# A change to a kernel

A Trainium2 kernel in raw Bass. Each change is traced through the code before it is run; then its result is given, and at the end why.

## The inputs

From the reference program:

~~~python
kernel_name = 'mk_xattn_seq_d4_seqx_r4_8c0454'
~~~

The reference program's inputs, by name, type and shape:

~~~text
x: float32 [32, 256, 256]
ctx_1024: float32 [32, 120, 256]
mask_SxS_ik1: int32 [256, 256]
mask_BxSxS2_bk1: bool [32, 256, 120]
L0_xattn_ln1_g: float32 [256]
L0_xattn_ln1_b: float32 [256]
L0_xattn_ln2_g: float32 [256]
L0_xattn_ln2_b: float32 [256]
L0_xattn_W_attn: float32 [256, 768]
L0_xattn_b_attn: float32 [768]
L0_xattn_W_aproj: float32 [256, 256]
L0_xattn_b_aproj: float32 [256]
L0_xattn_Wq: float32 [256, 256]
L0_xattn_bq: float32 [256]
L0_xattn_Wk: float32 [256, 256]
L0_xattn_bk: float32 [256]
L0_xattn_Wv: float32 [256, 256]
L0_xattn_bv: float32 [256]
L0_xattn_Wcproj: float32 [256, 256]
L0_xattn_bcproj: float32 [256]
L0_xattn_W_fc: float32 [256, 1024]
L0_xattn_b_fc: float32 [1024]
L0_xattn_W_mproj: float32 [1024, 256]
L0_xattn_b_mproj: float32 [256]
L1_xattn_q_w: float32 [256, 256]
L1_xattn_q_b: float32 [256]
L1_xattn_k_w: float32 [256, 256]
L1_xattn_k_b: float32 [256]
L1_xattn_v_w: float32 [256, 256]
L1_xattn_v_b: float32 [256]
L1_xattn_o_w: float32 [256, 256]
L1_xattn_o_b: float32 [256]
L1_xattn_cq_w: float32 [256, 256]
L1_xattn_cq_b: float32 [256]
L1_xattn_ck_w: float32 [256, 256]
L1_xattn_ck_b: float32 [256]
L1_xattn_cv_w: float32 [256, 256]
L1_xattn_cv_b: float32 [256]
L1_xattn_co_w: float32 [256, 256]
L1_xattn_co_b: float32 [256]
L1_xattn_lin1_w: float32 [256, 1024]
L1_xattn_lin1_b: float32 [1024]
L1_xattn_lin2_w: float32 [1024, 256]
L1_xattn_lin2_b: float32 [256]
L1_xattn_ln1_g: float32 [256]
L1_xattn_ln1_b: float32 [256]
L1_xattn_ln2_g: float32 [256]
L1_xattn_ln2_b: float32 [256]
L1_xattn_ln3_g: float32 [256]
L1_xattn_ln3_b: float32 [256]
L2_xattn_wq: float32 [256, 256]
L2_xattn_wk: float32 [256, 256]
L2_xattn_wv: float32 [256, 256]
L2_xattn_wo: float32 [256, 256]
L2_xattn_gamma: float32 [256]
L2_xattn_beta: float32 [256]
L3_xattn_w_q: float32 [256, 1024]
L3_xattn_w_k: float32 [256, 1024]
L3_xattn_w_v: float32 [256, 1024]
L3_xattn_w_fc: float32 [1024, 256]
L3_xattn_ln_gamma: float32 [256]
L3_xattn_ln_beta: float32 [256]
~~~

## The kernel

This version passes the check below. Parts that the changes do not touch are left out, as marked.

~~~python
from contextlib import ExitStack
import concourse.bass as bass
from concourse import mybir
ALU = mybir.AluOpType
ACT = mybir.ActivationFunctionType
AX_X = mybir.AxisListType.X
F32 = mybir.dt.float32
BF16 = mybir.dt.bfloat16
U8 = mybir.dt.uint8
I32 = mybir.dt.int32
P = 128
NB, T, C = 32, 256, 256
S2 = 120
H = 16
D = C // H
D3 = 64
FF = 4 * C
QT = T // P
FT = C // P
HG = 4
G = H // HG
FT3 = H * D3 // P
PARTS = 3
Q_SLOTS = (0, 0, 0, 1, 2, 1)
K_SLOTS = (2, 1, 0, 0, 0, 1)
SLOTS = len(Q_SLOTS)
KS = SLOTS * D
BIG = 2.0 ** 100
GELU_A = 0.044715
GELU_C = (2.0 / 3.141592653589793) ** 0.5
UNROLL = 4
FIRST = 8
LISTS = {
    "l0": {
        "PE": """
            scores_exp.own.11/2/3 scores_exp.own.10/2/2 probs_v.own.0/2/5 scores_exp.own.8/2/1 probs_v.own.1/2
            scores_exp.own.9/2/0 scores_exp.other.1/3/3 scores_exp.other.4/3/1 scores_exp.other.7/3/7 scores_exp.other.3/3/2
            scores_exp.other.5/3/6 scores_exp.other.0/3/5 project_v.other.0/2/3 scores_exp.other.2/3/1 scores_exp.other.6/3/6
            probs_v.other.0/3/5 scores_exp.own.15/2/2 probs_v.other.2/3/6 probs_v.other.1/3 scores_exp.own.14/2/1
            scores_exp.own.12/2/0 probs_v.other.3/3 scores_exp.own.13/2/5 probs_v.own.2/2/7 heads_q.other.0/3/1
            heads_q.other.1/3/6 probs_v.own.3/2 norm.0.0/1/0 heads_t.other.0/3/1 heads_q.own.0/2/2 heads_q.own.1/2/6
# ... lines 42 to 185 left out
def slots_of(part, slots):
    at = [n for n, x in enumerate(slots) if x == part]
    return slice(at[0], at[-1] + 1, at[1] - at[0] if len(at) > 1 else 1)
def stack_place(h):
    return h % (H // FT) * FT + h // (H // FT)
class Att:
    def __init__(self, kind, q, k, v, o, v_bias=None, masked=None, res="xb", slots=8):
        self.kind, self.masked, self.res, self.slots = kind, masked, res, slots
        self.q, self.k, self.v, self.o, self.v_bias = q, k, v, o, v_bias
        self.cross = kind == "cross"
        self.nk = S2 if self.cross else T
        self.scale = float(D) ** -0.5
    def max_jobs(self):
        jobs = []
        for t in range(QT):
            nk = P if self.kind == "causal" and t == 0 else self.nk
            n = 4 if nk <= P else 2
            for h in range(0, H, n):
                jobs.append((t, list(range(h, h + n)), nk))
        return jobs
    def exp_heads(self, j):
        n = 2 if self.cross else 1
        return list(range(j * n, j * n + n))
    def exp_count(self):
        return H // len(self.exp_heads(0))
class Step:
    def __init__(self, text):
        name, lag, *bank = text.split("/")
        kind, key, j = name.split(".")
        self.tag = (kind, key, int(j))
        self.lag, self.bank = int(lag), int(bank[0]) if bank else None
class Turn:
    def __init__(self, off, var=None):
        self.off, self.var = off, var
class Count:
    def __init__(self, sem, made, step=1):
        self.sem, self.step = sem, step
        self.at = {u.tag: i for i, u in enumerate(made)}
        self.lags = [u.lag for u in made]
        assert len(self.at) == len(made)
    def exact(self, turn, i):
        n = 0
        for j, lag in enumerate(self.lags):
            last = turn if j <= i else turn - 1
            n += max(0, min(last, NB - 1 + lag) - lag + 1)
        return self.step * n
    def latest_first(self, tags):
        return sorted(tags, key=lambda t: -self.lags[self.at[t]] * len(self.lags) - self.at[t])
    def steady(self, turn, i):
        return self.step * (len(self.lags) * turn + i + 1 - sum(self.lags))
class Where:
    def __init__(self):
        self.turn, self.lag, self.seen, self.now = None, 0, {}, set()
    def begin(self, turn):
        self.turn, self.seen = turn, {}
    def runs(self, u):
        self.lag, self.now = u.lag, set()
        if self.turn.var is not None:
            return True
        return 0 <= self.turn.off - u.lag < NB
    def _turn_of(self, count, tag, age):
        return self.turn.off - self.lag - age + count.lags[count.at[tag]]
    def new(self, count, tag, age=0):
        if self.turn.var is None and not 0 <= self.turn.off - self.lag - age < NB:
            return False
        at = self._turn_of(count, tag, age) * len(count.lags) + count.at[tag]
        if self.seen.get(id(count), -1 << 30) >= at:
            return False
        self.seen[id(count)] = at
        self.twice = id(count) in self.now
        self.now.add(id(count))
        return True
    def value(self, count, tag, age=0):
        t, i = self._turn_of(count, tag, age), count.at[tag]
        if self.turn.var is None:
            return count.exact(t, i)
        for first in (FIRST, NB - UNROLL):
            assert count.exact(first + t, i) == count.steady(first + t, i) > 0
        per = UNROLL * count.step * len(count.lags)
        return self.turn.var * per + count.steady(t, i)
    def element(self, ap):
        e = self.turn.off - self.lag
        if self.turn.var is None:
            return ap[e]
        axes = " ".join("abcde"[:len(ap.shape) - 1])
        return ap.rearrange(f"(i u) {axes} -> i u {axes}", u=UNROLL)[self.turn.var + e // UNROLL, e % UNROLL]
    def every(self, eng, body, lags):
        for t in range(FIRST):
            body(Turn(t))
        with eng.Fori(FIRST // UNROLL, NB // UNROLL) as var:
            for k in range(UNROLL):
                body(Turn(k, var))
        for t in range(NB, NB + lags):
            body(Turn(t))
def run_pass(nc, name, res, act):
    wide = "three" in res
    plan = {e: [Step(x) for x in text.split()] for e, text in LISTS[name].items()}
    lags = max(u.lag for us in plan.values() for u in us)
    atts = res["atts"]
    norms = res["norms"]
    holders = {b: [u for u in plan["PE"] if u.bank == b] for b in range(8)}
    bank_of = {u.tag: u.bank for u in plan["PE"]}
    with ExitStack() as ctx:
        def sb(n, shape, dt=F32):
            return ctx.enter_context(nc.sbuf_tensor(f"{name}_{n}", shape, dt))
        def sem(n):
            return ctx.enter_context(nc.semaphore(f"{name}_{n}"))
        def each(keys, n, shape, dt=F32):
            return {k: sb(f"{n}_{k}", shape, dt) for k in keys}
        x_in = sb("x_in", [P, QT, C])
# ... lines 296 to 310 left out
        q32 = {k: ot_raw[k][:, 0:2, :] for k in atts}
        k32 = {k: ot_raw[k][:, 2:4, 0:a.nk] for k, a in atts.items()}
        v_aug = {k: sb(f"v_aug_{k}", [P, 1 if a.cross else QT, H, 32]) for k, a in atts.items()}
        probs = {k: sb(f"probs_{k}", [P, a.slots, 512]) for k, a in atts.items()}
        mx = each(atts, "mx", [P, QT, H])
        nmf = each(atts, "nmf", [P, QT, H])
        nm_parts = each(atts, "nm_parts", [P, QT, PARTS, H], BF16)
        nm_t = each(atts, "nm_t", [PARTS * H, T], BF16)
        rec = each(atts, "rec", [P, QT, H])
        ctx_q = each(atts, "ctx_q", [P, QT, C])
        ctx_t = each(atts, "ctx_t", [P, FT, T])
        if wide:
            m_in = sb("m_in", [P, QT, S2], U8)
            m_rows = sb("m_rows", [P, QT, S2], BF16)
            m_cols = sb("m_cols", [S2, T], BF16)
            q3 = sb("q3", [P, FT3, T])
            kmask3 = sb("kmask3", [P, H, S2])
            v3 = sb("v3", [S2, H * D3])
            probs3 = sb("probs3", [P, 4, HG, S2])
# ... lines 330 to 339 left out
        banks = [ctx.enter_context(nc.psum_tensor(f"{name}_bank{i}", [P, 512], F32)) for i in range(8)]
        def counts(n, engine, kinds, key=None, step=1):
            return Count(sem(n), [u for u in plan[engine] if u.tag[0] in kinds and key in (None, u.tag[1])], step)
        a_full = counts("a_full", "PE", ("context", "norm", "turn", "project_q", "project_k", "project_q3", "project_k3",
# ... lines 344 to 348 left out
        d_done = counts("d_done", "DVE", ("mask", "project_v", "project_v3", "scores_max", "negate_t", "heads_q", "project_out",
                                          "ff_out", "project_out3"))
# ... lines 351 to 360 left out
        mask_ready = counts("mask_ready", "DVE", ("mask_rows",))
# ... lines 362 to 379 left out
        def settle(eng):
            eng.sem_inc(settled, 1)
        def latest(count, kind, key, n):
            return count.latest_first([(kind, key, i) for i in range(n)])[0]
        def last_exp(key):
            return latest(a_full, "scores_exp", key, atts[key].exp_count())
        def input_of(x):
            return (ct, ("context", "c", 0)) if x == "c" else (ht[x], ("turn" if x in res["turned"] else "norm", x, 0))
        @block.sync
        def _(sp):
# ... lines 390 to 396 left out
            def body(turn):
                w.begin(turn)
                for u in plan["SP"]:
                    if not w.runs(u):
                        continue
                    kind, key, j = u.tag
                    if kind == "load_x":
                        for count, tag in res["x_users"]({"a_full": a_full, "xb": xb_ready, "xhat": xhat_ready, "d_done": d_done}):
                            if w.new(count, tag, 1):
                                sp.wait_ge(count.sem, w.value(count, tag, 1))
                                settle(sp)
                        sp.dma_start(x_in[:, :, :], w.element(res["x"])).then_inc(x_loaded.sem, 16)
                    elif kind == "load_c":
                        if w.new(a_full, ("context", "c", 0), 1):
                            sp.wait_ge(a_full.sem, w.value(a_full, ("context", "c", 0), 1))
                            settle(sp)
                        sp.dma_start(c_in[:, :], w.element(res["ctx"])).then_inc(c_loaded.sem, 16)
                    elif kind == "load_m":
                        if w.new(mask_ready, ("mask_rows", "m", 0), 1):
                            sp.wait_ge(mask_ready.sem, w.value(mask_ready, ("mask_rows", "m", 0), 1))
                            settle(sp)
                        sp.dma_start(m_in[:, :, :], w.element(res["mask"])).then_inc(m_loaded.sem, 16)
                    elif kind in ("spill_q", "spill_k"):
                        x = kind[-1]
                        nt = T if x == "q" else atts[key].nk
                        if w.new(stacked[x, key], ("stack_" + x, key, 0), 1):
                            sp.wait_ge(stacked[x, key].sem, w.value(stacked[x, key], ("stack_" + x, key, 0), 1))
                            settle(sp)
                        ready, made = ((hi_ready, "split_hi_"), (mid_ready, "split_mid_"), (lo_ready, "split_lo_"))[j]
                        if w.new(ready, (made + x, key, 0)):
                            sp.wait_ge(ready.sem, w.value(ready, (made + x, key, 0)))
                            settle(sp)
                        src = (q_parts if x == "q" else k_parts)[key]
                        where = slots_of(j, Q_SLOTS if x == "q" else K_SLOTS)
                        dst = res["scratch"][x, key][where, :, :].rearrange("n p t -> p n t")
                        sp.dma_start(dst, src[:, j, None, :].broadcast_to((P, dst.shape[1], FT * nt))).then_inc(spilled[x, key].sem, 16)
                    elif kind in ("stack_q", "stack_k"):
                        x = kind[-1]
                        if w.new(a_full, last_exp(key), 1):
                            sp.wait_ge(a_full.sem, w.value(a_full, last_exp(key), 1))
                            settle(sp)
                        tag = latest(spilled[x, key], "spill_" + x, key, PARTS)
                        if w.new(spilled[x, key], tag):
                            sp.wait_ge(spilled[x, key].sem, w.value(spilled[x, key], tag))
                            settle(sp)
                        runs = res["scratch"][x, key].rearrange("n (d h) t -> (n d) h t", d=D)
                        stack = (qstack if x == "q" else kstack)[key]
                        sp.dma_start(stack[0:KS, :, :].rearrange("p (h f) t -> p h (f t)", f=FT), runs).then_inc(stacked[x, key].sem, 16)
                    elif kind == "nm_rows":
                        if w.new(d_done, ("negate_t", key, 0)):
                            sp.wait_ge(d_done.sem, w.value(d_done, ("negate_t", key, 0)))
                            settle(sp)
                        sp.dma_start(qstack[key][KS:KS + PARTS, :, :], nm_t[key][:, :]).then_inc(nm_rows[key].sem, 16)
                    elif kind == "store":
                        count, tag, src = res["last"]
                        count = {"xb": xb_ready, "d_done": d_done}[count]
                        if w.new(count, tag):
                            sp.wait_ge(count.sem, w.value(count, tag))
                            settle(sp)
                        sp.dma_start(w.element(res["out"]), {"xb": xb, "xn": xn}[src[0]][src[1]][:, :, :]).then_inc(stored.sem, 16)
            w.every(sp, body, lags)
            sp.wait_ge(stored.sem, NB * 16)
        @block.gpsimd
        def _(g):
            w = Where()
            k = 0
            for t, v in res["fill"]:
                nc.gpsimd.memset(t, v).then_inc(setup_g, 1)
                k += 1
            for key in atts:
# ... lines 467 to 480 left out
            for dst, x, y in res["add"]:
                nc.gpsimd.tensor_tensor(dst, x, y, ALU.add).then_inc(setup_g, 1)
                k += 1
            g.wait_ge(setup_g, k)
            assert k == res["n_setup_g"], k
            def body(turn):
                w.begin(turn)
                for u in plan["POOL"]:
                    if not w.runs(u):
                        continue
                    kind, key, j = u.tag
                    if kind == "stats":
                        if w.new(moments_ready, u.tag):
                            g.wait_ge(moments_ready.sem, w.value(moments_ready, u.tag))
                        settle(g)
                        nc.gpsimd.tensor_scalar(veps[key][:, :], meanvar[key][:, :, 1], norms[key]["eps"], None,
                                                ALU.add).then_inc(veps_ready.sem, 1)
                        if w.new(xhat_ready, ("norm", key, 0), 1):
                            g.wait_ge(xhat_ready.sem, w.value(xhat_ready, ("norm", key, 0), 1))
                        if w.new(veps_ready, u.tag):
                            g.wait_ge(veps_ready.sem, w.value(veps_ready, u.tag))
                        nc.gpsimd.tensor_tensor(rstd[key][:, :], veps[key][:, :], res["half"][:, 0:QT], ALU.pow).then_inc(rstd_ready.sem, 1)
                    elif kind == "xb":
                        how, src, made, mul, add, after = res["xb"][key]
                        if after[0] == "stored":
                            if w.new(stored, ("store", "x", 0), 1):
                                g.wait_ge(stored.sem, w.value(stored, ("store", "x", 0), 1))
                        else:
                            if w.new(d_done, after, 1):
                                g.wait_ge(d_done.sem, w.value(d_done, after, 1))
                        if how == "add":
                            if src == "x_in":
                                x = x_in
                                if w.new(x_loaded, made):
                                    g.wait_ge(x_loaded.sem, w.value(x_loaded, made))
                            else:
                                x = xn[src]
                                if w.new(d_done, made):
                                    g.wait_ge(d_done.sem, w.value(d_done, made))
                            settle(g)
                            nc.gpsimd.tensor_tensor(xb[key][:, :, :], x[:, :, :], add[:, None, :].broadcast_to((P, QT, C)),
                                                    ALU.add).then_inc(xb_ready.sem, 1)
                        else:
                            if w.new(xhat_ready, made):
                                g.wait_ge(xhat_ready.sem, w.value(xhat_ready, made))
                            settle(g)
                            nc.gpsimd.tensor_tensor(xb[key][:, :, :], xh[src][:, :, :], mul[:, None, :].broadcast_to((P, QT, C)),
                                                    ALU.mult).then_inc(xb_half.sem, 1)
                            if w.new(xb_half, u.tag):
                                g.wait_ge(xb_half.sem, w.value(xb_half, u.tag))
                            nc.gpsimd.tensor_tensor(xb[key][:, :, :], xb[key][:, :, :], add[:, None, :].broadcast_to((P, QT, C)),
                                                    ALU.add).then_inc(xb_ready.sem, 1)
                    elif kind in ("split_lo_q", "split_lo_k"):
                        x = kind[-1]
                        x32, parts = (q32[key], q_parts[key]) if x == "q" else (k32[key], k_parts[key])
                        if w.new(spilled[x, key], ("spill_" + x, key, 2), 1):
                            g.wait_ge(spilled[x, key].sem, w.value(spilled[x, key], ("spill_" + x, key, 2), 1))
                        if w.new(mid_ready, ("split_mid_" + x, key, 0)):
                            g.wait_ge(mid_ready.sem, w.value(mid_ready, ("split_mid_" + x, key, 0)))
                        settle(g)
                        f3 = [parts[:, i, :].rearrange("p (f t) -> p f t", f=FT) for i in range(PARTS)]
                        nc.gpsimd.tensor_tensor(f3[2], x32, f3[1], ALU.subtract).then_inc(lo_ready.sem, 1)
            w.every(g, body, lags)
        @block.scalar
        def _(act_e):
            w = Where()
            act_e.wait_ge(setup_dma, 16 * res["n_setup"])
            act_e.wait_ge(setup_g, res["n_setup_g"])
            act_e.wait_ge(setup_v, res["n_setup_v"])
            def copy(out, in_, scale=1.0):
                return nc.scalar.activation(out, in_, ACT.Copy, scale=scale)
            def affine(out, in_, scale, bias):
                return nc.scalar.activation(out, in_, ACT.Identity, scale=scale, bias=bias)
            def halves(ap):
                return ap.rearrange("p (f t) -> p f t", f=2)
            def body(turn):
                w.begin(turn)
                for u in plan["ACT"]:
# ... lines 559 to 561 left out
                    if kind == "context":
                        if w.new(a_full, u.tag):
                            act_e.wait_ge(a_full.sem, w.value(a_full, u.tag))
                        for count, tag in res["ct_users"](a_full, d_full):
                            if w.new(count, tag, 1):
                                if w.twice:
                                    settle(act_e)
                                act_e.wait_ge(count.sem, w.value(count, tag, 1))
                        copy(ct[:, :, :], banks[bank_of[u.tag]][:, 0:FT * S2].rearrange("p (f t) -> p f t", f=FT)).then_inc(a_done.sem, 1)
                    elif kind in ("norm", "turn"):
                        if w.new(a_full, u.tag):
# ... lines 573 to 659 left out
                    elif kind == "project_q3":
                        if w.new(a_full, u.tag):
                            act_e.wait_ge(a_full.sem, w.value(a_full, u.tag))
                        for tag in a_full.latest_first([("scores3", "three", QT * j + t) for t in range(QT)]):
                            if w.new(a_full, tag, 1):
                                if w.twice:
                                    settle(act_e)
                                act_e.wait_ge(a_full.sem, w.value(a_full, tag, 1))
                        copy(q3[:, 2 * j:2 * j + 2, :], halves(banks[bank_of[u.tag]][:, :]), -float(D3) ** -0.5).then_inc(a_done.sem, 1)
                    elif kind == "project_k3":
                        if w.new(a_full, u.tag):
# ... lines 671 to 681 left out
                    elif kind == "scores3":
# ... lines 683 to 685 left out
                        if w.new(a_full, ("turn3", key, user), age):
                            if w.twice:
                                settle(act_e)
                            act_e.wait_ge(a_full.sem, w.value(a_full, ("turn3", key, user), age))
                        bank = banks[bank_of[u.tag]]
                        for n in range(HG):
# ... lines 692 to 695 left out
                    elif kind == "turn3":
# ... lines 697 to 700 left out
                        if w.new(a_full, ("probs_v3", key, user), age):
                            if w.twice:
                                settle(act_e)
                            act_e.wait_ge(a_full.sem, w.value(a_full, ("probs_v3", key, user), age))
                        copy(probs_t3[:, half % 2, :, t * P:(t + 1) * P],
                             banks[bank_of[u.tag]][0:S2, :].rearrange("p (h t) -> p h t", h=HG)).then_inc(a_done.sem, 1)
                    elif kind == "probs_v3":
                        if w.new(a_full, u.tag):
                            act_e.wait_ge(a_full.sem, w.value(a_full, u.tag))
                        if w.new(d_full, ("project_out3", key, j), 1):
                            act_e.wait_ge(d_full.sem, w.value(d_full, ("project_out3", key, j), 1))
                        copy(ot3[:, 2 * j:2 * j + 2, :], halves(banks[bank_of[u.tag]][:, :])).then_inc(a_done.sem, 1)
            w.every(act_e, body, lags)
        @block.vector
        def _(dve):
            w = Where()
            dve.wait_ge(setup_dma, 16 * res["n_setup"])
            dve.wait_ge(setup_g, res["n_setup_g"])
            v = nc.vector
            k = 0
            for ins in res["dve_setup"](v):
                ins.then_inc(setup_v, 1)
# ... lines 723 to 725 left out
            def body(turn):
                w.begin(turn)
                for u in plan["DVE"]:
# ... lines 729 to 765 left out
                    elif kind == "mask_rows":
                        if w.new(m_loaded, ("load_m", "m", 0)):
                            dve.wait_ge(m_loaded.sem, w.value(m_loaded, ("load_m", "m", 0)))
                        if w.new(d_full, latest(d_full, "scores_max", "two", 8), 1):
                            dve.wait_ge(d_full.sem, w.value(d_full, latest(d_full, "scores_max", "two", 8), 1))
                        v.tensor_scalar(m_rows[:, :, :], m_in[:, :, :], 0.0, -BIG, ALU.not_equal, ALU.mult).then_inc(mask_ready.sem, 1)
                    elif kind == "mask":
                        if w.new(d_full, u.tag):
                            dve.wait_ge(d_full.sem, w.value(d_full, u.tag))
                        if w.new(a_full, last_exp("two"), 1):
                            dve.wait_ge(a_full.sem, w.value(a_full, last_exp("two"), 1))
                        v.tensor_copy(m_cols[:, :], banks[bank_of[u.tag]][0:S2, 0:T // 2].bitcast(BF16)).then_inc(d_done.sem, 1)
                    elif kind in ("split_hi_q", "split_hi_k", "split_rest_q", "split_rest_k", "split_mid_q", "split_mid_k"):
                        x = kind[-1]
# ... lines 780 to 812 left out
                    elif kind == "project_v3":
                        if w.new(d_full, u.tag):
                            dve.wait_ge(d_full.sem, w.value(d_full, u.tag))
                        for tag in a_full.latest_first([("probs_v3", "three", i) for i in range(2 * j, 2 * j + 2)]):
                            if w.new(a_full, tag, 1):
                                if w.twice:
                                    settle(dve)
                                dve.wait_ge(a_full.sem, w.value(a_full, tag, 1))
                        v.tensor_copy(v3[:, 512 * j:512 * j + 512], banks[bank_of[u.tag]][0:S2, :]).then_inc(d_done.sem, 1)
                    elif kind == "scores_max":
                        t, heads, nk = atts[key].max_jobs()[j]
                        if w.new(d_full, u.tag):
                            dve.wait_ge(d_full.sem, w.value(d_full, u.tag))
                        first = stack_place(heads[0])
                        v.tensor_reduce(mx[key][:, t, first:first + FT * len(heads) - FT + 1:FT],
                                        banks[bank_of[u.tag]][:, 0:len(heads) * nk].rearrange("p (h k) -> p h k", k=nk),
                                        AX_X, ALU.max).then_inc(d_done.sem, 1)
                    elif kind == "negate":
                        lim = 2.0 ** 90 if atts[key].masked == "each" else 3.0e38
                        pt, f = nm_parts[key], nmf[key][:, :, :]
                        if j == 0:
                            tag = latest(d_done, "scores_max", key, len(atts[key].max_jobs()))
                            if w.new(d_done, tag):
                                dve.wait_ge(d_done.sem, w.value(d_done, tag))
                        else:
                            if w.new(negate_step, ("negate", key, j - 1)):
# ... lines 839 to 852 left out
                    elif kind == "negate_t":
                        if w.new(d_full, u.tag):
                            dve.wait_ge(d_full.sem, w.value(d_full, u.tag))
                        if w.new(nm_rows[key], ("nm_rows", key, 0), 1):
                            dve.wait_ge(nm_rows[key].sem, w.value(nm_rows[key], ("nm_rows", key, 0), 1))
                        v.tensor_copy(nm_t[key][:, :], banks[bank_of[u.tag]][0:PARTS * H, 0:T // 2].bitcast(BF16)).then_inc(d_done.sem, 1)
                    elif kind == "heads_rec":
                        if w.new(d_full, ("heads_q", key, j)):
# ... lines 861 to 863 left out
                    elif kind == "heads_q":
# ... lines 865 to 869 left out
                        v.tensor_tensor(ctx_q[key][:, j, :].rearrange("p (h d) -> p h d", d=D), by_head[:, :, 0:D],
                                        rec[key][:, j, :, None].broadcast_to((P, H, D)), ALU.mult).then_inc(d_done.sem, 1)
                    elif kind in ("project_out", "project_out3", "ff_out"):
                        how, src, made, dst, users = res["sum_of"][key]
# ... lines 874 to 895 left out
                    elif kind == "ff_in":
                        if w.new(a_done, u.tag):
                            dve.wait_ge(a_done.sem, w.value(a_done, u.tag))
                        x, sq = ff_x[:, j % 2], ff_u[:, j % 2]
                        v.scalar_tensor_tensor(sq, sq, 1.0, x, ALU.add, ALU.mult).then_inc(poly_ready.sem, 1)
                    elif kind == "ff_mid":
                        if w.new(tanh_ready, u.tag):
# ... lines 903 to 907 left out
                    elif kind == "scores3":
# ... lines 909 to 913 left out
                        v.tensor_reduce(negmax3[:, j % QT, h:h + HG], banks[bank_of[u.tag]][:, 0:HG * S2].rearrange("p (h k) -> p h k", k=S2),
                                        AX_X, ALU.min).then_inc(negmax3_ready.sem, 1)
                    elif kind == "turn3_rec":
                        if w.new(a_done, ("scores3", key, j)):
                            dve.wait_ge(a_done.sem, w.value(a_done, ("scores3", key, j)))
                        v.reciprocal(rec3[:, j, :], den3[:, j, :]).then_inc(recip3_ready.sem, 1)
                    elif kind == "turn3":
                        if w.new(recip3_ready, ("turn3_rec", key, j)):
                            dve.wait_ge(recip3_ready.sem, w.value(recip3_ready, ("turn3_rec", key, j)))
                        p3 = probs3[:, j % 4, :, :]
                        v.tensor_tensor(p3, p3, rec3[:, j, :, None].broadcast_to((P, HG, S2)), ALU.mult).then_inc(normed3_ready.sem, 1)
            w.every(dve, body, lags)
        @block.tensor
        def _(pe):
            w = Where()
            pe.wait_ge(setup_dma, 16 * res["n_setup"])
            pe.wait_ge(setup_g, res["n_setup_g"])
            pe.wait_ge(setup_v, res["n_setup_v"])
            ident, identb = res["ident"], res["identb"]
            def mm(out, lhsT, rhs, first):
                return nc.tensor.matmul(out, lhsT, rhs, start=first, stop=True, skip_group_check=True)
            def take(u):
                same = holders[u.bank]
                at = same.index(u) - 1
                while w.turn.var is None and at >= -len(same) * (lags + 1):
                    if 0 <= w.turn.off + at // len(same) - same[at % len(same)].lag < NB:
                        break
                    at -= 1
                before, turns = same[at % len(same)], -(at // len(same))
                kind, key, j = before.tag
                age = before.lag + turns - u.lag
                if before.tag in a_done.at or kind == "probs_v":
                    tag = (kind, key, j // 2) if kind == "probs_v" else before.tag
                    if w.new(a_done, tag, age):
                        if w.twice:
                            settle(pe)
                        pe.wait_ge(a_done.sem, w.value(a_done, tag, age))
                else:
                    if w.new(d_done, before.tag, age):
                        if w.twice:
                            settle(pe)
                        pe.wait_ge(d_done.sem, w.value(d_done, before.tag, age))
                return banks[u.bank]
            def body(turn):
                w.begin(turn)
                for u in plan["PE"]:
# ... lines 960 to 989 left out
                    elif kind == "mask":
                        if w.new(mask_ready, ("mask_rows", "m", 0)):
                            pe.wait_ge(mask_ready.sem, w.value(mask_ready, ("mask_rows", "m", 0)))
                        bank = take(u)
                        settle(pe)
# ... lines 995 to 1037 left out
                        for c in range(FT):
                            ins = mm(bank[0:S2, :], x[:, c, :], wt[:, c, 512 * j:512 * j + 512], c == 0)
                        ins.then_inc(d_full.sem, 1)
                    elif kind == "scores_max":
                        a = atts[key]
                        t, heads, nk = a.max_jobs()[j]
                        for x in "qk":
                            if w.new(stacked[x, key], ("stack_" + x, key, 0)):
                                pe.wait_ge(stacked[x, key].sem, w.value(stacked[x, key], ("stack_" + x, key, 0)))
                        if a.masked == "each":
                            if w.new(mask_ready, ("mask_rows", "m", 0)):
                                pe.wait_ge(mask_ready.sem, w.value(mask_ready, ("mask_rows", "m", 0)))
                        bank = take(u)
                        for n, h in enumerate(heads):
                            ins = mm(bank[:, n * nk:(n + 1) * nk], qstack[key][0:KS, stack_place(h), t * P:(t + 1) * P],
                                     kstack[key][0:KS, stack_place(h), 0:nk], n == 0)
                        n = len(heads)
                        whole = bank[:, 0:n * nk].rearrange("p (h k) -> p h k", k=nk)
                        if a.kind == "causal":
                            ins = mm(whole[:, :, nk - P:nk], identb[:, :], res["causal_rows"][:, None, :].broadcast_to((P, n, P)), False)
                        elif a.masked == "all":
                            ins = mm(whole, identb[:, :], res["mask_rows"][:, t, None, :].broadcast_to((P, n, nk)), False)
                        elif a.masked == "each":
                            ins = mm(whole, identb[:, :], m_rows[:, t, None, :].broadcast_to((P, n, nk)), False)
                        ins.then_inc(d_full.sem, 1)
                    elif kind == "negate_t":
                        if w.new(negate_step, ("negate", key, 4)):
                            pe.wait_ge(negate_step.sem, w.value(negate_step, ("negate", key, 4)))
                        bank = take(u)
                        settle(pe)
                        for t in range(QT):
                            ins = nc.tensor.transpose(bank[0:PARTS * H, t * P // 2:(t + 1) * P // 2].bitcast(BF16),
                                                      nm_parts[key][:, t, :, :].rearrange("p a h -> p (a h)"), identb[:, :])
# ... lines 1071 to 1179 left out
                                pe.wait_ge(a_done.sem, w.value(a_done, tag))
                        if w.new(d_done, ("project_v3", "three", j // 2)):
                            pe.wait_ge(d_done.sem, w.value(d_done, ("project_v3", "three", j // 2)))
                        bank = take(u)
                        for n in range(HG):
                            h = HG * j + n
                            ins = mm(bank[64 * (n % 2):64 * (n % 2) + 64, n // 2 * T:(n // 2 + 1) * T], v3[:, h * D3:(h + 1) * D3],
                                     probs_t3[:, j % 2, n, :], True)
                        ins.then_inc(a_full.sem, 1)
            w.every(pe, body, lags)
def build(nc, ins, out):
    x1 = nc.dram_tensor("between_0_1", (NB, T, C), F32).ap()
    x2 = nc.dram_tensor("between_1_2", (NB, T, C), F32).ap()
    q_scratch = [nc.dram_tensor(f"q_parts{i}", (SLOTS, P, FT * T), BF16).ap() for i in range(2)]
    k_scratch = [nc.dram_tensor(f"k_parts{i}", (SLOTS, P, FT * n), BF16).ap() for i, n in enumerate((T, S2))]
    ctx_1024 = ins["ctx_1024"]
    def rows(t):
        return t.rearrange("i (q p) c -> i p q c", p=P)
    def common(ctx, name):
        def sb(n, shape, dt=F32):
            return ctx.enter_context(nc.sbuf_tensor(f"{name}_{n}", shape, dt))
        r = {"fill": [], "weight_loads": [], "add": [], "sb": sb, "made": []}
        r["ident"], r["identb"] = sb("ident", [P, P]), sb("identb", [P, P], BF16)
        r["half"] = sb("half", [P, QT])
        r["fill"].append((r["half"][:, :], -0.5))
        r.update(dve_setup=lambda v: [], n_setup_v=0)
        return r
    def weight(r, n, src):
        k, m = src.shape
        t = r["sb"](n, [P, k // P, m])
        r["weight_loads"].append((t[:, :, :], src.rearrange("(c p) n -> p c n", p=P)))
        return t
    def column(r, n, src):
        k = src.shape[0] // P
        t = r["sb"](n, [P, k])
        r["weight_loads"].append((t[:, :], src.rearrange("(c p) -> p c", p=P)))
        return t
    def spread(r, n, src):
        t = r["sb"](n, [P, C])
        r["weight_loads"].append((t[:, :], src.partition_broadcast(P)))
        return t
    def prepare(r, name):
        with ExitStack() as c:
            zeroed = c.enter_context(nc.semaphore(f"{name}_zeroed"))
            made = c.enter_context(nc.semaphore(f"{name}_made"))
            block = c.enter_context(nc.Block())
            @block.gpsimd
            def _(g):
                n = 0
                for t in [r["ident"], r["identb"]] + r["made"]:
                    nc.gpsimd.memset(t[:, :], 0.0).then_inc(zeroed, 1)
                    n += 1
                g.wait_ge(zeroed, n)
                k = 0
                def select(v, op, fill, base, pattern, mult):
                    nonlocal k
                    nc.gpsimd.affine_select(out=v, in_=v, compare_op=op, fill=fill, base=base, pattern=pattern,
                                            channel_multiplier=mult).then_inc(made, 1)
                    k += 1
                    g.wait_ge(made, k)
                for t in (r["ident"], r["identb"]):
                    select(t[:, :], ALU.not_equal, 1.0, 0, [[-1, P]], 1)
                if "causal_rows" in r:
                    select(r["causal_rows"][:, :], ALU.is_ge, -BIG, 0, [[-1, P]], 1)
                    select(r["causal_cols"][:, :], ALU.is_ge, -BIG, 0, [[1, P]], -1)
                g.wait_ge(made, k)
    def finish(r, name, act):
        r["n_setup"] = len(r["weight_loads"])
        r["n_setup_g"] = len(r["fill"]) + 3 * len(r["atts"]) + len(r["add"]) + ("three" in r)
        run_pass(nc, name, r, act)
    with ExitStack() as ctx:
        r = common(ctx, "l0")
        sb = r["sb"]
        r["causal_rows"], r["causal_cols"] = sb("causal_rows", [P, P], BF16), sb("causal_cols", [P, P], BF16)
        r["made"] = [r["causal_rows"], r["causal_cols"]]
        i = {k[len("L0_xattn_"):]: v for k, v in ins.items() if k.startswith("L0_")}
        w_q0, w_k0, w_q, w_k, w_v = (weight(r, n, i[m]) for n, m in (("w_q0", "q0"), ("w_k0", "k0"), ("wq", "Wq"),
                                                                     ("wk", "Wk"), ("wv", "Wv")))
        w_v0 = weight(r, "w_v0", i["W_attn"][:, 2 * C:3 * C])
        w_ao, w_co = weight(r, "w_ao", i["W_aproj"]), weight(r, "w_co", i["Wcproj"])
        w_fc, w_mp = weight(r, "w_fc", i["W_fc"]), weight(r, "w_mp", i["W_mproj"])
        bq0, bk0, bv0 = column(r, "bq0", i["bq0"]), column(r, "bk0", i["bk0"]), spread(r, "bv0", i["b_attn"][2 * C:3 * C])
        bq, bk, bv = column(r, "bq", i["bq"]), column(r, "bk", i["bk"]), spread(r, "bv", i["bv"])
# ... lines 1263 to 1292 left out
        sb = r["sb"]
# ... lines 1294 to 1302 left out
        r["mask_rows"], r["mask_cols"] = sb("mask_rows", [P, QT, T], BF16), sb("mask_cols", [P, QT, T], BF16)
# ... lines 1304 to 1306 left out
        def masks(v):
            return [v.tensor_scalar(r["mask_rows"][:, :, :], mask_i[:, :, :], 0.0, -BIG, ALU.not_equal, ALU.mult),
                    v.tensor_scalar(r["mask_cols"][:, :, :], mask_j[:, :, :], 0.0, -BIG, ALU.not_equal, ALU.mult)]
# ... lines 1310 to 1335 left out
        sb = r["sb"]
# ... lines 1337 to 1361 left out
def kernel(**inputs):
# ... lines 1363 to 1377 left out
    for name, a in inputs.items():
        a = _np.ascontiguousarray(a)
        arrays[f"in_{name}"] = a
        aps[name] = nc.dram_tensor(f"in_{name}", a.shape, _mybir.dt.from_np(a.dtype), kind="ExternalInput").ap()
    out = nc.dram_tensor("out_0", (NB, T, C), F32, kind="ExternalOutput").ap()
# ... lines 1383 to 1386 left out
~~~

## The check

Each version is built for the chip and then run in the instruction-level simulator with its race detector on. The run must end, and the outputs must be finite and agree with the reference within bounds. A version can fail by a data race, a semaphore race, a deadlock, NaN or inf, wrong values, a read of memory that it has not written, or a refusal by the build. The simulator fills memory that was never written with NaN and refuses most reads of bytes that still belong to an earlier tile.

## Change 1, to the kernel above

~~~diff
--- before.py
+++ after.py
@@ -28,8 +28,6 @@
 BIG = 2.0 ** 100
 GELU_A = 0.044715
 GELU_C = (2.0 / 3.141592653589793) ** 0.5
-UNROLL = 4
-FIRST = 8
 LISTS = {
     "l0": {
         "PE": """
@@ -215,8 +213,8 @@
         self.tag = (kind, key, int(j))
         self.lag, self.bank = int(lag), int(bank[0]) if bank else None
 class Turn:
-    def __init__(self, off, var=None):
-        self.off, self.var = off, var
+    def __init__(self, off):
+        self.off = off
 class Count:
     def __init__(self, sem, made, step=1):
         self.sem, self.step = sem, step
@@ -231,8 +229,6 @@
         return self.step * n
     def latest_first(self, tags):
         return sorted(tags, key=lambda t: -self.lags[self.at[t]] * len(self.lags) - self.at[t])
-    def steady(self, turn, i):
-        return self.step * (len(self.lags) * turn + i + 1 - sum(self.lags))
 class Where:
     def __init__(self):
         self.turn, self.lag, self.seen, self.now = None, 0, {}, set()
@@ -240,13 +236,11 @@
         self.turn, self.seen = turn, {}
     def runs(self, u):
         self.lag, self.now = u.lag, set()
-        if self.turn.var is not None:
-            return True
         return 0 <= self.turn.off - u.lag < NB
     def _turn_of(self, count, tag, age):
         return self.turn.off - self.lag - age + count.lags[count.at[tag]]
     def new(self, count, tag, age=0):
-        if self.turn.var is None and not 0 <= self.turn.off - self.lag - age < NB:
+        if not 0 <= self.turn.off - self.lag - age < NB:
             return False
         at = self._turn_of(count, tag, age) * len(count.lags) + count.at[tag]
         if self.seen.get(id(count), -1 << 30) >= at:
@@ -257,25 +251,11 @@
         return True
     def value(self, count, tag, age=0):
         t, i = self._turn_of(count, tag, age), count.at[tag]
-        if self.turn.var is None:
-            return count.exact(t, i)
-        for first in (FIRST, NB - UNROLL):
-            assert count.exact(first + t, i) == count.steady(first + t, i) > 0
-        per = UNROLL * count.step * len(count.lags)
-        return self.turn.var * per + count.steady(t, i)
+        return count.exact(t, i)
     def element(self, ap):
-        e = self.turn.off - self.lag
-        if self.turn.var is None:
-            return ap[e]
-        axes = " ".join("abcde"[:len(ap.shape) - 1])
-        return ap.rearrange(f"(i u) {axes} -> i u {axes}", u=UNROLL)[self.turn.var + e // UNROLL, e % UNROLL]
-    def every(self, eng, body, lags):
-        for t in range(FIRST):
-            body(Turn(t))
-        with eng.Fori(FIRST // UNROLL, NB // UNROLL) as var:
-            for k in range(UNROLL):
-                body(Turn(k, var))
-        for t in range(NB, NB + lags):
+        return ap[self.turn.off - self.lag]
+    def every(self, body, lags):
+        for t in range(NB + lags):
             body(Turn(t))
 def run_pass(nc, name, res, act):
     wide = "three" in res
@@ -454,7 +434,7 @@
                             sp.wait_ge(count.sem, w.value(count, tag))
                             settle(sp)
                         sp.dma_start(w.element(res["out"]), {"xb": xb, "xn": xn}[src[0]][src[1]][:, :, :]).then_inc(stored.sem, 16)
-            w.every(sp, body, lags)
+            w.every(body, lags)
             sp.wait_ge(stored.sem, NB * 16)
         @block.gpsimd
         def _(g):
@@ -540,7 +520,7 @@
                         settle(g)
                         f3 = [parts[:, i, :].rearrange("p (f t) -> p f t", f=FT) for i in range(PARTS)]
                         nc.gpsimd.tensor_tensor(f3[2], x32, f3[1], ALU.subtract).then_inc(lo_ready.sem, 1)
-            w.every(g, body, lags)
+            w.every(body, lags)
         @block.scalar
         def _(act_e):
             w = Where()
@@ -710,7 +690,7 @@
                         if w.new(d_full, ("project_out3", key, j), 1):
                             act_e.wait_ge(d_full.sem, w.value(d_full, ("project_out3", key, j), 1))
                         copy(ot3[:, 2 * j:2 * j + 2, :], halves(banks[bank_of[u.tag]][:, :])).then_inc(a_done.sem, 1)
-            w.every(act_e, body, lags)
+            w.every(body, lags)
         @block.vector
         def _(dve):
             w = Where()
@@ -820,13 +800,25 @@
                                 dve.wait_ge(a_full.sem, w.value(a_full, tag, 1))
                         v.tensor_copy(v3[:, 512 * j:512 * j + 512], banks[bank_of[u.tag]][0:S2, :]).then_inc(d_done.sem, 1)
                     elif kind == "scores_max":
-                        t, heads, nk = atts[key].max_jobs()[j]
+                        a, bank = atts[key], banks[bank_of[u.tag]]
+                        t, heads, nk = a.max_jobs()[j]
                         if w.new(d_full, u.tag):
                             dve.wait_ge(d_full.sem, w.value(d_full, u.tag))
-                        first = stack_place(heads[0])
-                        v.tensor_reduce(mx[key][:, t, first:first + FT * len(heads) - FT + 1:FT],
-                                        banks[bank_of[u.tag]][:, 0:len(heads) * nk].rearrange("p (h k) -> p h k", k=nk),
-                                        AX_X, ALU.max).then_inc(d_done.sem, 1)
+                        if a.masked == "each":
+                            if w.new(mask_ready, ("mask_rows", "m", 0)):
+                                dve.wait_ge(mask_ready.sem, w.value(mask_ready, ("mask_rows", "m", 0)))
+                        if a.kind != "causal" and a.masked is None:
+                            first = stack_place(heads[0])
+                            ins = v.tensor_reduce(mx[key][:, t, first:first + FT * len(heads) - FT + 1:FT],
+                                                  bank[:, 0:len(heads) * nk].rearrange("p (h k) -> p h k", k=nk), AX_X, ALU.max)
+                        else:
+                            add = (res["causal_rows"][:, T - nk:T] if a.kind == "causal" else
+                                   res["mask_rows"][:, t, :] if a.masked == "all" else m_rows[:, t, :])
+                            for n, h in enumerate(heads):
+                                at = stack_place(h)
+                                scores = bank[:, n * nk:(n + 1) * nk]
+                                ins = v.tensor_tensor_reduce(scores, scores, add, 1.0, -3.0e38, ALU.add, ALU.max, mx[key][:, t, at:at + 1])
+                        ins.then_inc(d_done.sem, 1)
                     elif kind == "negate":
                         lim = 2.0 ** 90 if atts[key].masked == "each" else 3.0e38
                         pt, f = nm_parts[key], nmf[key][:, :, :]
@@ -922,7 +914,7 @@
                             dve.wait_ge(recip3_ready.sem, w.value(recip3_ready, ("turn3_rec", key, j)))
                         p3 = probs3[:, j % 4, :, :]
                         v.tensor_tensor(p3, p3, rec3[:, j, :, None].broadcast_to((P, HG, S2)), ALU.mult).then_inc(normed3_ready.sem, 1)
-            w.every(dve, body, lags)
+            w.every(body, lags)
         @block.tensor
         def _(pe):
             w = Where()
@@ -935,7 +927,7 @@
             def take(u):
                 same = holders[u.bank]
                 at = same.index(u) - 1
-                while w.turn.var is None and at >= -len(same) * (lags + 1):
+                while at >= -len(same) * (lags + 1):
                     if 0 <= w.turn.off + at // len(same) - same[at % len(same)].lag < NB:
                         break
                     at -= 1
@@ -1044,21 +1036,10 @@
                         for x in "qk":
                             if w.new(stacked[x, key], ("stack_" + x, key, 0)):
                                 pe.wait_ge(stacked[x, key].sem, w.value(stacked[x, key], ("stack_" + x, key, 0)))
-                        if a.masked == "each":
-                            if w.new(mask_ready, ("mask_rows", "m", 0)):
-                                pe.wait_ge(mask_ready.sem, w.value(mask_ready, ("mask_rows", "m", 0)))
                         bank = take(u)
                         for n, h in enumerate(heads):
                             ins = mm(bank[:, n * nk:(n + 1) * nk], qstack[key][0:KS, stack_place(h), t * P:(t + 1) * P],
                                      kstack[key][0:KS, stack_place(h), 0:nk], n == 0)
-                        n = len(heads)
-                        whole = bank[:, 0:n * nk].rearrange("p (h k) -> p h k", k=nk)
-                        if a.kind == "causal":
-                            ins = mm(whole[:, :, nk - P:nk], identb[:, :], res["causal_rows"][:, None, :].broadcast_to((P, n, P)), False)
-                        elif a.masked == "all":
-                            ins = mm(whole, identb[:, :], res["mask_rows"][:, t, None, :].broadcast_to((P, n, nk)), False)
-                        elif a.masked == "each":
-                            ins = mm(whole, identb[:, :], m_rows[:, t, None, :].broadcast_to((P, n, nk)), False)
                         ins.then_inc(d_full.sem, 1)
                     elif kind == "negate_t":
                         if w.new(negate_step, ("negate", key, 4)):
@@ -1186,7 +1167,7 @@
                             ins = mm(bank[64 * (n % 2):64 * (n % 2) + 64, n // 2 * T:(n // 2 + 1) * T], v3[:, h * D3:(h + 1) * D3],
                                      probs_t3[:, j % 2, n, :], True)
                         ins.then_inc(a_full.sem, 1)
-            w.every(pe, body, lags)
+            w.every(body, lags)
 def build(nc, ins, out):
     x1 = nc.dram_tensor("between_0_1", (NB, T, C), F32).ap()
     x2 = nc.dram_tensor("between_1_2", (NB, T, C), F32).ap()
@@ -1240,7 +1221,7 @@
                 for t in (r["ident"], r["identb"]):
                     select(t[:, :], ALU.not_equal, 1.0, 0, [[-1, P]], 1)
                 if "causal_rows" in r:
-                    select(r["causal_rows"][:, :], ALU.is_ge, -BIG, 0, [[-1, P]], 1)
+                    select(r["causal_rows"][:, :], ALU.is_ge, -BIG, P, [[-1, T]], 1)
                     select(r["causal_cols"][:, :], ALU.is_ge, -BIG, 0, [[1, P]], -1)
                 g.wait_ge(made, k)
     def finish(r, name, act):
@@ -1250,7 +1231,7 @@
     with ExitStack() as ctx:
         r = common(ctx, "l0")
         sb = r["sb"]
-        r["causal_rows"], r["causal_cols"] = sb("causal_rows", [P, P], BF16), sb("causal_cols", [P, P], BF16)
+        r["causal_rows"], r["causal_cols"] = sb("causal_rows", [P, T], BF16), sb("causal_cols", [P, P], BF16)
         r["made"] = [r["causal_rows"], r["causal_cols"]]
         i = {k[len("L0_xattn_"):]: v for k, v in ins.items() if k.startswith("L0_")}
         w_q0, w_k0, w_q, w_k, w_v = (weight(r, n, i[m]) for n, m in (("w_q0", "q0"), ("w_k0", "k0"), ("wq", "Wq"),
~~~

### Trace

1. The diff, in order.
   - `UNROLL`, `FIRST`, `Turn.var` and `steady` go. `runs`, `new`, `value` and `element` lose their loop-variable branch.
   - `every(body, lags)` becomes `for t in range(NB + lags)`, and the five engine calls follow.
   - The vector `scores_max` branch gains a `mask_ready` wait. For masked kinds it issues one `tensor_tensor_reduce` per head, in place in the bank, with column output in `mx`.
   - `take` loses its `var` test.
   - The tensor `scores_max` branch loses the `mask_ready` wait and the mask matmul.
   - `causal_rows` grows to `[P, T]` and its select becomes base `P`, pattern `[[-1, T]]`.

2. Turns. The old order was 0 to 7, then var 2 to 7 with k 0 to 3, which is turns 8 to 31, then 32 to 31+lags. The new range covers 0 to 31+lags in the same order. Every turn runs the steps with `0 <= off - lag < 32`. In the old steady part that test was always meant to hold, since the asserts compare `exact` and `steady`. The work is the same.

3. Do the wait values change? `value` returned `count.exact(t, i)` outside the loop, and in the loop `var * per + steady`. `steady` is `step*(L*turn + i + 1 - sum(lags))`. `exact` gives `last - lag + 1` per entry when no clip acts. With two entries of lags 0 and 1, at turn 8, i = 1, `exact` gives 9 + 8 = 17 and `steady` gives 16 + 2 - 1 = 17. The old asserts check both ends of the loop. Values and totals are unchanged. `stored` still ends at 32 * 16 = 512.

4. `element` returns `ap[off - lag]`. The old view `(i u)` with `[var + e // 4, e % 4]` names element `4*var + e`, the same one. For turn 9 and lag 2, var = 2 and k = 1 give e = -1, so index [1, 3], which is element 7, and `ap[7]` agrees. `new` now applies its range test on every turn. With a past age on a middle turn such as 20 it passes, as before.

5. `take` now walks back on all turns. In the middle the first candidate is already in range, so the loop breaks at once with the same `at`. Near turn 0 and past 31 it is the former code.

6. Causal mask. The select keeps 0 where `128 + p - j >= 0` and fills `-BIG` otherwise. For t = 1, nk = 256: `[:, 0:256]`, query 128+p against key j, kept for j <= 128+p. For t = 0, `max_jobs` gives nk = 128: `[:, 128:256]`, key jj = j - 128, kept for jj <= p. Both are correct. The memset `t[:, :]` over `r["made"]` covers all 256 columns before the select, and `g.wait_ge(zeroed, n)` stands between them.

7. Shapes and operands. `scores` is `[128, nk]`. "all" uses `[:, t, :]` of width T = 256. "each" uses `m_rows[:, t, :]` of width 120 = S2. The removed code broadcast those same slices to `(P, n, nk)`, so the widths fit. One input is in PSUM and the other in SBUF, and the output is fp32 in PSUM. The Trainium skill's PSUM page allows one PSUM tensor input on VectorE and requires 4-byte writes, and both hold. The argument order is not settled by any printed use of this instruction; scale 1.0, seed -3.0e38, add then max, column output reads consistently.

8. Values. Score plus `-2^100` rounds to about `-2^100` in fp32, as the accumulating matmul did, and `2^100` is exact in bf16. The seed -3e38 lies below `-2^100` (about -1.27e30), so a fully masked row still yields about `-BIG`. The old tensor_reduce wrote heads at `first` with step `FT`. The new code writes `stack_place(h)` per head. For heads 0 to 3, FT = 2 and H // FT = 8, so the places are 0, 2, 4, 6. For 8 to 11 they are 1, 3, 5, 7. The same columns are filled.

9. Bank ordering. The first matmul still has `n == 0` as start and the last matmul now carries `then_inc(d_full.sem, 1)`. The vector engine waits on `d_full` before touching the bank. Its in-place writes end with one `d_done` on the last head. Does that cover the earlier heads? The skill gives VectorE a strict FIFO queue and says the next op does not start until the pipe empties, so earlier heads precede it. It warns that a same-engine read of fresh output needs a semaphore, but the heads use disjoint bank columns and disjoint `mx` columns, and `negate` waits on `d_done` before reading `mx`. The next bank user waits on `d_done` in `take`. Nobody else reads the masked bank in the printed lines.

10. Who writes the mask before the vector read? `causal_rows` is filled in `prepare`, whose gpsimd block waits `made` before it ends. `m_rows` is written by the vector step `mask_rows`, and the new branch waits `mask_ready`. Could that wait stick? Formerly the tensor engine waited for the same `mask_ready` before the `d_full` that vector waits on, so vector order must already put `mask_rows` first. There is no deadlock.

11. `res["mask_rows"]` is written by `dve_setup` with `setup_v` increments. PE and ACT wait `setup_v`. The vector engine's own wait, if any, would lie in lines 723 to 725, left out. Even without one, the first reader also waits on `d_full`, and PE first waits `setup_v >= n_setup_v`, so the order holds transitively.

12. Overwriting `m_rows`. `mask_rows` for the next element waits `d_full` of the last `scores_max`, age 1, which now only shows PE done. The vector read is on the same engine, so safety needs at least `mask_rows` of e+1 after the `scores_max` reads of e in the vector list. That list is left out, so this stays a risk and not a finding. PE's transposes of `m_rows` keep their own `mask_ready` wait.

13. Space and names. `causal_rows` grows by 256 bytes per partition in l0 only. In the printed lines it is otherwise read only where rewritten. The new locals `a`, `bank`, `add`, `ins` are all assigned before use in the branch.

14. Weighing: no certain fault follows from the printed lines. The riskiest new access is the in-place vector write and read of the score bank, closed by `dve.wait_ge(d_full.sem, ...)` and `ins.then_inc(d_done.sem, 1)`. The remaining doubt is the hidden list order for `mask_rows` and the signature of the reduce. The forecast is a pass.

Verdict before the run: it passes the check (chance of passing: 81 in 100).

### Result

The version passed the check. It also gave the right result on a Trainium2 chip.

## Why change 1 passed

A near version failed with a data race:

~~~text
RaceCondition: Single-core race (core 0)
WRITE(l0_masked) without proper synchronization with prior op WRITE(l0_masked) which is DVE instruction #16, but this WRITE is only synchronized with DVE instructions through #13.
[cut]
~~~

From that version to this one (the hunks that bear on the fault; 11 others are left out):

~~~diff
--- before.py
+++ after.py
@@ -318,5 +298,4 @@
         nm_t = each(atts, "nm_t", [PARTS * H, T], BF16)
         rec = each(atts, "rec", [P, QT, H])
-        masked = sb("masked", [P, T], BF16)
         ctx_q = each(atts, "ctx_q", [P, QT, C])
         ctx_t = each(atts, "ctx_t", [P, FT, T])
@@ -838,6 +817,6 @@
                             for n, h in enumerate(heads):
                                 at = stack_place(h)
-                                ins = v.tensor_tensor_reduce(masked[:, 0:nk], bank[:, n * nk:(n + 1) * nk], add, 1.0, -3.0e38,
-                                                             ALU.add, ALU.max, mx[key][:, t, at:at + 1])
+                                scores = bank[:, n * nk:(n + 1) * nk]
+                                ins = v.tensor_tensor_reduce(scores, scores, add, 1.0, -3.0e38, ALU.add, ALU.max, mx[key][:, t, at:at + 1])
                         ins.then_inc(d_done.sem, 1)
                     elif kind == "negate":
~~~

The likeliest place to break was the elementwise result of the per-head `tensor_tensor_reduce`. The instruction must write the masked scores somewhere, though only the maximum in `mx` is wanted. The near version wrote every head's result to one shared tile, `masked[:, 0:nk]`. Its run reported a WRITE of `l0_masked` against the earlier WRITE by DVE instruction #16, while the later write was synchronized only through #13. The pair is likely two heads' reduces following each other with no wait between; the message does not name the second instruction. So the rule, taken from the message, is that two writes to the same bytes by the vector engine, with no wait or explicit drain that covers the first, count as a race: the checker does not accept DVE queue order.

This version writes `scores`, that is `bank[:, n * nk:(n + 1) * nk]`, so each head has its own columns, and `mx[key][:, t, at:at + 1]` differs per head as well. Across jobs, the bank is protected by `d_full`, waited on before the first write, and by `d_done`, which `take` waits on before the next matmul. In the printed lines nothing reads `masked`; whether the near version harms a chip is not run. The other hunks are not printed; their number and the line offsets fit the unrolling of the loop.

The trace in hindsight. Step 9 decided it: "the heads use disjoint bank columns and disjoint `mx` columns", with `d_full` before and `d_done` after. One support in that step is false: "the next op does not start until the pipe empties, so earlier heads precede it". The Trainium skill's VectorE page adds that a next op that is not held starts earlier, and the near run shows that queue order alone did not satisfy the checker. The disjoint columns remove the race between heads without it. They do not show that the last head's `d_done` covers the earlier heads; that rests on in-order completion, which the message's "through #13" implies and the passing run accepted.

Steps 11 and 12 leaned on left-out lines, and step 7 left the argument order open. The result settles the argument order as accepted and right. It also shows no reported race on `m_rows`, though the list order behind that stays unprinted.

To carry over. When a matmul-added mask becomes a vector reduce per head, check where each discarded elementwise result lands: in this case a shared scratch rewritten by vector instructions without a covering wait was reported as a race, while each head's own bank columns passed.
